# A change to a kernel

A Trainium2 kernel in raw Bass. Each change is traced through the code before it is run; then its result is given, and at the end why.

## The inputs

From the reference program:

~~~python
kernel_name = 'mk_xattn_ffn_d4_seqx_r8_e91ff7'
~~~

The reference program's inputs, by name, type and shape:

~~~text
x: float32 [128, 64, 128]
ctx_1024: float32 [128, 64, 128]
mask_Bx1xSxS2_if1: int32 [128, 1, 64, 64]
mask_Bx1x1xS2_bk0: bool [128, 1, 1, 64]
mask_Bx1xSxS2_ik1: int32 [128, 1, 64, 64]
mask_BxSxS2_ik1: int32 [128, 64, 64]
L0_xattn_W_q: float32 [128, 128]
L0_xattn_b_q: float32 [128]
L0_xattn_W_k: float32 [128, 128]
L0_xattn_b_k: float32 [128]
L0_xattn_W_v: float32 [128, 128]
L0_xattn_b_v: float32 [128]
L0_xattn_W_o: float32 [128, 128]
L0_xattn_b_o: float32 [128]
L0_ffn_gate_w: float32 [128, 8]
L0_ffn_gate_b: float32 [8]
L0_ffn_expert_w: float32 [8, 128, 128]
L0_ffn_expert_b: float32 [8, 128]
L1_xattn_Wq: float32 [128, 128]
L1_xattn_Wk: float32 [128, 128]
L1_xattn_Wv: float32 [128, 128]
L1_xattn_Wo: float32 [128, 128]
L1_xattn_rel_bias: float32 [16, 32]
L1_ffn_gate_w: float32 [2, 128]
L1_ffn_w1: float32 [2, 128, 512]
L1_ffn_b1: float32 [2, 512]
L1_ffn_w2: float32 [2, 512, 128]
L1_ffn_b2: float32 [2, 128]
L1_ffn_sw1: float32 [128, 512]
L1_ffn_sb1: float32 [512]
L1_ffn_sw2: float32 [512, 128]
L1_ffn_sb2: float32 [128]
L2_xattn_Wq: float32 [128, 128]
L2_xattn_bq: float32 [128]
L2_xattn_Wk: float32 [128, 128]
L2_xattn_bk: float32 [128]
L2_xattn_Wv: float32 [128, 128]
L2_xattn_bv: float32 [128]
L2_xattn_Wo: float32 [128, 128]
L2_xattn_bo: float32 [128]
L2_ffn_router_w: float32 [7, 128]
L2_ffn_routing_bias: float32 [7]
L2_ffn_sw1: float32 [352, 128]
L2_ffn_sw2: float32 [128, 352]
L2_ffn_sw3: float32 [352, 128]
L2_ffn_ew1: float32 [7, 352, 128]
L2_ffn_ew2: float32 [7, 128, 352]
L2_ffn_ew3: float32 [7, 352, 128]
L3_xattn_gamma: float32 [128]
L3_xattn_beta: float32 [128]
L3_ffn_Wq: float32 [4, 128, 128]
L3_ffn_bq: float32 [4, 128]
L3_ffn_Wk: float32 [4, 128, 128]
L3_ffn_bk: float32 [4, 128]
L3_ffn_Wv: float32 [4, 128, 128]
L3_ffn_bv: float32 [4, 128]
L3_ffn_Wg1: float32 [128, 128]
L3_ffn_bg1: float32 [128]
L3_ffn_Wg2: float32 [128, 4]
L3_ffn_bg2: float32 [4]
L3_ffn_Wo: float32 [128, 128]
L3_ffn_bo: float32 [128]
~~~

## The kernel

This version passes the check below. Parts that the changes do not touch are left out, as marked.

~~~python
from contextlib import ExitStack
import itertools
import math
import numpy as np
import concourse.bass as bass
from concourse import mybir
ALU = mybir.AluOpType
ACT = mybir.ActivationFunctionType
AX = mybir.AxisListType
F32 = mybir.dt.float32
F32R = mybir.dt.float32r
BF16 = mybir.dt.bfloat16
# ... lines 13 to 15 left out
S = 64
B2 = 2
H = 16
# ... lines 19 to 24 left out
def wait(eng, sem, n, last=None):
    if isinstance(n, int):
        if last is not None:
            n = min(n, last)
        if n <= 0:
            return
    eng.wait_ge(sem, n)
# ... lines 32 to 44 left out
def allocate(c, nc, ctx, NT):
# ... lines 46 to 53 left out
    c.ident_bf = c.sb("ident_bf", [P, P], BF16)
    c.head_of_row = c.sb("head_of_row", [P, 4])
    c.batch_of_row = c.sb("batch_of_row", [P, P], BF16)
def load_x(c, x_dram, parts, sems, rel=None, first=None):
# ... lines 58 to 61 left out
    with ExitStack() as ctx:
# ... lines 63 to 65 left out
        if rel:
            table = ctx.enter_context(c.nc.sbuf_tensor("rel_table", [H, 32], F32))
            line = ctx.enter_context(c.nc.sbuf_tensor("rel_line", [H, 2 * S], F32))
            flip = ctx.enter_context(c.nc.sbuf_tensor("rel_flip_f32", [P, P], F32))
# ... lines 70 to 81 left out
        def _(act):
            if rel:
                act.dma_start(table[:, :], rel["dram"]).then_inc(loaded, 16)
# ... lines 85 to 91 left out
        def _(pool):
# ... lines 93 to 96 left out
            run(pool.tensor_copy(c.ident_bf[:, :], c.ident[:, :]))
            run(pool.memset(c.head_of_row[:, :], 1.0))
            run(pool.memset(c.batch_of_row[:, :], 1.0))
# ... lines 100 to 105 left out
            for g in range(4):
                part = c.batch_of_row[32 * g:32 * g + 32, :]
# ... lines 108 to 111 left out
            if rel:
                run = chain(pool, flipped)
                run(pool.memset(flip[:, :], 0.0))
                for total in (S - 1, S - 1 + S, S - 1 + P):
                    run(pool.affine_select(out=flip[:, :], in_=flip[:, :], compare_op=ALU.not_equal, fill=1.0,
                                           base=-total, pattern=[[1, P]], channel_multiplier=1))
                run(pool.tensor_copy(rel["flip"][:, :], flip[:, :]))
                pool.wait_ge(lined, len(runs))
                pool.dma_start(rel["scratch"], line[:, :]).then_inc(written, 16)
# ... lines 121 to 124 left out
        def _(dve):
            if rel:
# ... lines 127 to 137 left out
def spread_relative(sp, rel, spread):
    for b in range(B2):
        sp.dma_start(rel["bias"][S * b:S * b + S, :, :],
                     bass.AP(rel["scratch"].tensor, 0, [[1, S], [2 * S, H], [1, S]])).then_inc(spread, 16)
def split_relative(pool, rel, spread, made):
    bias, high, parts = rel["bias"], rel["high"], rel["parts"]
# ... lines 144 to 149 left out
class Scales:
    def __init__(self, c, name, sems, den=None, times=None, tiles=None):
        self.tiles = slice(0, tiles or c.NT)
# ... lines 153 to 209 left out
def attention(c, name, sems, w, mask=None, key_mask=False, rel=None, scale=1.0, ctxT=None, q_bias=None, k_bias=None,
# ... lines 211 to 214 left out
    masked = mask is not None
    with ExitStack() as ctx:
        sb = lambda n, shape, dt=F32: ctx.enter_context(nc.sbuf_tensor(f"{name}_{n}", shape, dt))
        pb = lambda n, shape: ctx.enter_context(nc.psum_tensor(f"{name}_{n}", shape, F32))
# ... lines 219 to 232 left out
        PT = sb("probs_T", [P, 2, 8, P])
# ... lines 234 to 236 left out
        if masked:
# ... lines 238 to 240 left out
        psS = pb("S", [P, 4, 512])
# ... lines 242 to 247 left out
        mask_loaded = [sem(f"mask_loaded{r}") for r in range(RING)] if masked else []
        xhat_made, xT_done, xT_kept = sem("xhat_made"), sem("xT_done"), sem("xT_kept")
        qk_done, qk_kept, v_done, v_kept = sem("qk_done"), sem("qk_kept"), sem("v_done"), sem("v_kept")
        wide_made, mask_made, s_done = sem("wide_made"), sem("mask_made"), sem("s_done")
        max_made, less_made = sem("max_made"), sem("less_made")
# ... lines 253 to 264 left out
        if ready:
            others, CH = slice(ready, NT), 8
# ... lines 267 to 280 left out
        def _(sp):
            def step(i, r):
# ... lines 283 to 291 left out
                for u, s in at(i, r, 0):
# ... lines 293 to 295 left out
                    if masked:
                        wait(sp, mask_made, u - 3)
# ... lines 298 to 308 left out
                run_steps(sp, NT, DEPTH, RING, step)
                if ready:
                    sp.wait_ge(c.written, 16)
                for dst, src in late:
                    sp.dma_start(dst, src).then_inc(late_landed, 16)
                if late:
                    sp.wait_ge(late_landed, 16 * len(late))
                if split:
                    sp.wait_ge(split_stored, 16 * EXPERTS)
            else:
                for u in range(0, NT, GT):
                    sp.wait_ge(x_summed, u + GT)
                    sp.dma_start(out[u * P:(u + GT) * P, :].rearrange("(t p) d -> p t d", p=P), c.x[:, u:u + GT, :]
                                 ).then_inc(stored, 16)
                sp.wait_ge(stored, 16 * (NT // GT))
        @block.gpsimd
        def _(pool):
            if key_mask:
                pool.memset(M_raw[:, :, :, :], 1).then_inc(mask_filled, 1)
            pool.memset(Vb[:, :, :, :, :, :], 0.0).then_inc(zeroed, 1)
            pool.wait_ge(zeroed, 1)
            pool.memset(Vb[0:S, :, :, :, 0, DH:DH + 1], 1.0).then_inc(zeroed, 1)
            pool.memset(Vb[S:P, :, :, :, 1, DH:DH + 1], 1.0).then_inc(zeroed, 1)
            pool.wait_ge(zeroed, 3)
            def step(i, r):
                if masked:
                    for u, s in at(i, r, 2):
                        wait(pool, mask_loaded[s], turns(u, s, 64))
                        wait(pool, s_done, u - 3)
                if moe:
                    for u, s in at(i, r, 1):
                        wait(pool, xhat_made, u + 1)
                for u, s in at(i, r, 3):
                    wait(pool, qk_kept, u + 1)
                    wait(pool, s_done, u - 3)
                    pool.tensor_tensor(
                        wide[:, s],
                        flat[:, s, :].rearrange("p (b n) -> p b n", b=B2).unsqueeze(2).broadcast_to([P, B2, 4, S]),
                        c.head_of_row[:, :].unsqueeze(1).unsqueeze(3).broadcast_to([P, B2, 4, S]),
                        ALU.mult).then_inc(wide_made, 1)
                if not moe:
                    for u, s in at(i, r, 0):
                        wait(pool, xT_done, u - 3)
                        scales.ready(pool, u)
                        pool.tensor_scalar(xhat[:, s, :], c.x[:, u, :], c.rstd[:, bass.ds(u, 1)],
                                           c.nmr[:, bass.ds(u, 1)], ALU.mult, ALU.add).then_inc(xhat_made, 1)
                if ready and i == ready - 1:
                    wait(pool, rest_made, 1)
                if masked:
                    for u, s in at(i, r, 2):
                        pool.tensor_scalar(Mb[:, s], M_raw[:, s], 0.0, MASKED, ALU.is_equal, ALU.mult
                                           ).then_inc(mask_made, 1)
                if out_bias is not None:
                    for u, s in at(i, r, 1):
                        pool.tensor_tensor(c.x[:, u, :], c.x[:, u, :], out_bias, ALU.add).then_inc(x_based, 1)
                if split and i % 8 in (4, 5, 6) and i // 8 < EXPERTS:
                    e, q = i // 8, i % 8 - 4
                    piece = slice(q * PIECE, (q + 1) * PIECE)
                    if q == 0:
                        pool.wait_ge(raw_loaded, 16 * (e + 1))
                        wait(pool, split_stored, 16 * e)
                    pool.tensor_copy(halves[:, 0, piece], raw[:, piece]).then_inc(hi_made, 1)
                    pool.wait_ge(hi_made, 3 * e + q + 1)
                    pool.tensor_tensor(halves[:, 1, piece], raw[:, piece], halves[:, 0, piece], ALU.subtract
                                       ).then_inc(lo_made, 1)
            run_steps(pool, NT, DEPTH, RING, step)
            if gates:
                gate_constants(pool, gates, sem("gate_constants"), 4)
        @block.tensor
        def _(pe):
            def transposed(u, s, half):
                for gj in range(4):
                    h = 8 * half + 2 * gj
                    mm = pe.transpose(psPT[:, P * gj:P * gj + P],
                                      less[:, s % 2, h:h + 2, :].rearrange("p h k -> p (h k)"), c.ident[:, :])
                return mm
            def step(i, r):
                if isinstance(i, int) and 2 <= i < 6:
                    for _ in range(12):
                        pe.matmul(psO[:, 0:P], c.ident_bf[:, :], c.ident_bf[:, :], start=True, stop=True)
                for u, s in at(i, r, 4):
                    wait(pe, qk_kept, u + 2, NT)
# ... lines 391 to 397 stand in the diff
                    else:
                        for b in range(B2):
                            for h in range(2):
                                mm = pe.matmul(psQKV[S * h:S * h + S, 256 + S * b:256 + S * b + S].rearrange(
                                    "p (g d) -> p g d", d=DH), xT[:, s, b * S:b * S + S],
                                               Wc[:, s, b, 2 * P:3 * P].rearrange(
                                                   "k (g h d) -> k g h d", g=8, h=2)[:, :, h, :],
                                               start=b == 0, stop=True, skip_group_check=True)
# ... lines 406 to 434 stand in the diff
                    mm.then_inc(s_done, 1)
                for u, s in at(i, r, 1):
                    wait(pe, xhat_made, u + 1)
                    wait(pe, xT_kept, u)
                    wait(pe, x_summed, u - 6)
                    pe.transpose(psTY[:, 0:P], xhat[:, s, :], c.ident[:, :]).then_inc(xT_done, 1)
                for u, s in at(i, r, 7):
                    wait(pe, on_made, u + 1)
                    pe.transpose(psO[:, ON:ON + P], On[:, s, :], c.ident[:, :]).then_inc(oT_done, 1)
                for u, s in at(i, r, 5):
                    wait(pe, less_made, u + 1)
                    wait(pe, pt1_kept, u)
                    transposed(u, s, 0).then_inc(pt0_done, 1)
                for u, s in at(i, r, 2):
                    wait(pe, xT_kept, u + 1)
                    wait(pe, qk_kept, u)
                    wait(pe, v_kept, u - 1)
                    if not moe:
                        wait(pe, ctx_loaded[s], turns(u, s, 16))
                    if moe:
                        wait(pe, wc_made, u + 1)
                        for o in (0, P):
                            for b in range(B2):
                                mm = pe.matmul(psQKV[:, o + S * b:o + S * b + S], Wc[:, s, b, o:o + P],
                                               xT[:, s, S * b:S * b + S], start=o == 0 and b == 0, stop=True,
                                               skip_group_check=True)
                    else:
                        pe.matmul(psQKV[:, 0:P], w["q"][:, 0, :], xT[:, s, :], start=True, stop=True,
                                  skip_group_check=True)
                        mm = pe.matmul(psQKV[:, P:2 * P], w["k"][:, 0, :], ctx_sb[:, s, :], start=False, stop=True,
                                       skip_group_check=True)
                    mm.then_inc(qk_done, 1)
                for u, s in at(i, r, 6):
                    wait(pe, oT_kept, u)
                    wait(pe, v_kept, u + 1)
                    wait(pe, pt1_kept, u + 1)
                    for gj in range(8):
                        for q in (0, 2, 1, 3):
                            rows = slice(32 * q, 32 * q + 32)
                            mm = pe.matmul(psO[rows, 18 * gj:18 * gj + 18], PT[:, s % 2, gj, rows],
                                           Vb[:, s, q // 2, gj].rearrange("p h d -> p (h d)"),
                                           start=gj == 0, stop=True, skip_group_check=True,
                                           tile_position=(0, 32 * q))
                    mm.then_inc(o_done, 1)
                for u, s in at(i, r, 7):
                    wait(pe, oT_kept, u + 1)
                    wait(pe, xT_kept, u + 7, NT)
                    wait(pe, x_summed, u)
                    pe.matmul(psTY[:, Y:Y + P], oT[:, s, :], w["o"][:, :], start=True, stop=True,
                              skip_group_check=True).then_inc(y_done, 1)
                for u, s in at(i, r, 5):
                    wait(pe, pt0_kept, u + 1)
                    transposed(u, s, 1).then_inc(pt1_done, 1)
            run_steps(pe, NT, DEPTH, RING, step)
        @block.scalar
        def _(act):
            if scales:
                scales.scalar(act)
            def step(i, r):
                if moe:
                    for u, s in at(i, r, 0):
                        _, first_at = nc.values_load_multi_w_load_instructions(
                            moe["at"][0:1, 0, bass.ds(B2 * u, B2)], engines=(mybir.EngineType.Activation,),
                            min_val=0, max_val=3 * 3 * P, skip_runtime_bounds_check_because=IN_RANGE)
                for u, s in at(i, r, 4):
                    if isinstance(u, int) and u == 0:
                        act.wait_ge(zeroed, 3)
                    wait(act, v_done, u + 1)
                    wait(act, o_done, u - 3)
                    for h in range(2):
                        if not moe:
                            for b in range(B2):
                                last = act.activation(
                                    Vb[S * h:S * h + S, s, b, :, h, 0:DH],
                                    psQKV[S * b:S * b + S, 256:384].rearrange(
                                        "p (g h d) -> p h g d", g=8, h=2)[:, h], ACT.Copy)
                            continue
                        last = act.activation(
                            Vb[S * h:S * h + S, s, :, :, h, 0:DH],
                            psQKV[S * h:S * h + S, 256:384].rearrange("p (b g d) -> p b g d", b=B2, g=8), ACT.Copy)
                    last.then_inc(v_kept, 1)
                if moe:
                    for u, s in at(i, r, 0):
                        wait(act, wc_made, u - 3)
                        act.activation(Wa[:, s, 0, :], w_all[:, bass.ds(first_at[0], 3 * P)], ACT.Copy,
                                       scale=moe["two"][:, 0, bass.ds(B2 * u, 1)])
                for u, s in at(i, r, 7):
                    wait(act, oT_done, u + 1)
                    wait(act, y_done, u - 3)
                    if moe:
                        for b in range(B2):
                            last = act.activation(oT[:, s, S * b:S * b + S], psO[:, ON + S * b:ON + S * b + S],
                                                  ACT.Identity, bias=moe["v_bias"][:, bass.ds(B2 * u + b, 1)])
                        last.then_inc(oT_kept, 1)
                    elif v_bias_col is not None:
                        act.activation(oT[:, s, :], psO[:, ON:ON + P], ACT.Identity, bias=v_bias_col
                                       ).then_inc(oT_kept, 1)
                    else:
                        act.activation(oT[:, s, :], psO[:, ON:ON + P], ACT.Copy).then_inc(oT_kept, 1)
                if not moe:
                    for u, s in at(i, r, 1):
                        wait(act, xT_done, u + 1)
                        wait(act, qk_done, u - 3)
                        act.activation(xT[:, s, :], psTY[:, 0:P], ACT.Copy).then_inc(xT_kept, 1)
                for u, s in at(i, r, 5):
                    wait(act, o_done, u - 1)
                    wait(act, pt0_done, u + 1)
                    act.activation(PT[:, s % 2, 0:4, :].rearrange("p g n -> p (g n)"), psPT[:, :], ACT.Exp
                                   ).then_inc(pt0_kept, 1)
                for u, s in at(i, r, 2):
                    wait(act, qk_done, u + 1)
                    wait(act, s_done, u - 3)
                    wait(act, wide_made, u - 3)
                    qd, kd = still, flat
                    if moe:
                        for b in range(B2):
                            cols = slice(S * b, S * b + S)
                            act.activation(qd[:, s, cols], psQKV[:, cols], ACT.Identity, scale=scale,
                                           bias=moe["q_bias"][:, bass.ds(B2 * u + b, 1)])
                            last = act.activation(kd[:, s, cols], psQKV[:, P + S * b:P + S * b + S], ACT.Identity,
                                                  bias=moe["k_bias"][:, bass.ds(B2 * u + b, 1)])
                        last.then_inc(qk_kept, 1)
                    elif q_bias is not None:
                        scales.ready(act, u, True)
                        act.activation(qd[:, s, :], psQKV[:, 0:P], ACT.Identity, scale=scale, bias=q_bias)
                        act.activation(kd[:, s, :], psQKV[:, P:2 * P], ACT.Identity, bias=k_bias).then_inc(qk_kept, 1)
                    else:
                        act.activation(qd[:, s, :], psQKV[:, 0:P], ACT.Copy)
                        act.activation(kd[:, s, :], psQKV[:, P:2 * P], ACT.Copy).then_inc(qk_kept, 1)
                if moe:
                    for u, s in at(i, r, 0):
                        act.activation(Wa[:, s, 1, :], w_all[:, bass.ds(first_at[1], 3 * P)], ACT.Copy,
                                       scale=moe["two"][:, 0, bass.ds(B2 * u + 1, 1)]).then_inc(wa_made, 1)
                for u, s in at(i, r, 5):
                    wait(act, pt1_done, u + 1)
                    act.activation(PT[:, s % 2, 4:8, :].rearrange("p g n -> p (g n)"), psPT[:, :], ACT.Exp
                                   ).then_inc(pt1_kept, 1)
                for u, s in at(i, r, 0) if moe else ():
                    wait(act, xT_done, u - 3)
                    act.activation(xhat[:, s, :], c.x[:, u, :], ACT.Identity, bias=c.nmr[:, bass.ds(u, 1)],
                                   scale=c.rstd[:, bass.ds(u, 1)]).then_inc(xhat_made, 1)
            run_steps(act, NT, DEPTH, RING, step)
        @block.vector
        def _(dve):
            if scales:
                scales.vector(dve)
# ... lines 581 to 587 stand in the diff
                    for u, s in at(i, r, 1):
                        _, second_at = nc.values_load_multi_w_load_instructions(
                            moe["at"][0:1, 1, bass.ds(B2 * u, B2)], engines=(mybir.EngineType.DVE,),
                            min_val=0, max_val=3 * 3 * P, skip_runtime_bounds_check_because=IN_RANGE)
                        wait(dve, xT_done, u + 1)
                        wait(dve, v_done, u - 3)
                        dve.tensor_copy(xT[:, s, :], psTY[:, 0:P]).then_inc(xT_kept, 1)
# ... lines 595 to 601 stand in the diff
                                      ).then_inc(less_made, 1)
                if moe:
                    for u, s in at(i, r, 1):
                        wait(dve, wa_made, u + 1)
                        for b in range(B2):
                            last = dve.scalar_tensor_tensor(
                                out=Wc[:, s, b, :], in0=w_all[:, bass.ds(second_at[b], 3 * P)],
                                scalar=moe["two"][:, 1, bass.ds(B2 * u + b, 1)], in1=Wa[:, s, b, :],
                                op0=ALU.mult, op1=ALU.add)
                        last.then_inc(wc_made, 1)
                for u, s in at(i, r, 6):
                    wait(dve, o_done, u + 1)
                    wait(dve, oT_done, u - 3)
                    Ov = psO[:, 0:144].rearrange("p (h d) -> p h d", d=DH + 1)
                    dve.reciprocal(rden[:, s, :].unsqueeze(2), Ov[:, :, DH:DH + 1]).then_inc(rden_made, 1)
                    wait(dve, rden_made, u + 1)
                    dve.tensor_tensor(On[:, s, :].rearrange("p (h d) -> p h d", d=DH), Ov[:, :, 0:DH],
                                      rden[:, s, :].unsqueeze(2).broadcast_to([P, H, DH]), ALU.mult
                                      ).then_inc(on_made, 1)
                for u, s in at(i, r, 7):
                    wait(dve, y_done, u + 1)
                    if out_bias is not None:
                        wait(dve, x_based, u + 1)
                    dve.tensor_tensor(c.x[:, u, :], psTY[:, Y:Y + P], c.x[:, u, :], ALU.add).then_inc(x_summed, 1)
                if not moe:
                    for u, s in at(i, r, 7):
                        wait(dve, x_summed, u + 1)
                        dve.bn_stats(c.stats[:, u, :], c.x[:, u, :]).then_inc(stats_made, 1)
                if ready and isinstance(i, int):
                    for q in chunks_at.get(i, ()):
                        dve.wait_ge(c.landed[q], 16)
                        for t in range(q * CH, q * CH + CH):
                            dve.bn_stats(c.stats[:, t, :], c.x[:, t, :]).then_inc(rest_stats, 1)
                    if i == 8:
                        dve.wait_ge(rest_stats, NT - ready)
                        rest.moments(dve, 0, 0)
                        rest.between(dve, 0)
                    if i == 9:
                        rest.total(dve, 0)
                        rest.variance(dve, 0)
                    if i == 10:
                        rest.seed(dve, 0)
                        rest.squared(dve, 0, 0)
                    if i == 11:
                        rest.scaled(dve, 0, 0)
                        rest.refined(dve, 0, 0, 0)
                    if i == 12:
                        rest.squared(dve, 0, 1)
                        rest.scaled(dve, 0, 1)
                    if i == 13:
                        rest.refined(dve, 0, 0, 1)
                        rest.squared(dve, 0, 2)
                    if i == 14:
                        rest.scaled(dve, 0, 2)
                        rest.refined(dve, 0, 0, 2)
                        rest.shift(dve, 0, 0)
            run_steps(dve, NT, DEPTH, RING, step)
            if not moe:
                dve.wait_ge(stats_made, NT)
def linear_attention(c, name, sems, w, mask, scale, ctxT, q_bias, k_bias, v_bias, out_bias, times):
    nc, NT = c.nc, c.NT
    DEPTH = 8
    FILL = 1e-9
    with ExitStack() as ctx:
        sb = lambda n, shape, dt=F32: ctx.enter_context(nc.sbuf_tensor(f"{name}_{n}", shape, dt))
        pb = lambda n, shape: ctx.enter_context(nc.psum_tensor(f"{name}_{n}", shape, F32))
        sem = lambda n: sems(f"{name}_{n}")
        xhat, xT = sb("xhat", [P, RING, P]), sb("xT", [P, RING, P])
        ctx_sb = sb("ctxT", [P, RING, P])
        flat, still = sb("flat", [P, RING, P]), sb("still", [P, RING, P])
        wide = sb("wide", [P, RING, B2, 4, S])
        Vj = sb("Vj", [P, RING, 4 * (P + DH)])
        M_raw = sb("mask_raw", [P, RING, S], I32)
        W = sb("weights", [P, RING, H, S])
        X, mark = sb("X", [P, 2, P]), sb("mark", [P, 1])
        psS, psX = pb("S", [P, 4, 512]), pb("psX", [P, B2, 512])
        psTQK, psVY = pb("TQK", [P, 512]), pb("VY", [P, 512])
        Q, K, Y = P, 2 * P, P
        ctx_loaded = [sem(f"ctx_loaded{r}") for r in range(RING)]
        mask_loaded = [sem(f"mask_loaded{r}") for r in range(RING)]
# ... lines 682 to 722 left out
        def _(pe):
            def step(i, r):
                if isinstance(i, int) and 1 <= i < 5:
                    for _ in range(24):
                        pe.matmul(psX[:, 0, 0:P], c.ident_bf[:, :], c.ident_bf[:, :], start=True, stop=True)
                for u, s in at(i, r, 5):
                    wait(pe, w_made, u + 1)
                for u, s in at(i, r, 4):
                    wait(pe, wide_made, u + 1)
                    for g in range(4):
                        for b in range(B2):
                            mm = pe.matmul(psS[S * b:S * b + S, g, 0:256],
# ... lines 735 to 737 left out
                    mm.then_inc(s_done, 1)
# ... lines 739 to 764 left out
                for u, s in at(i, r, 5):
                    if u >= NT - 3:
                        wait(pe, v_kept, u + 1)
                    for j in range(4):
                        for g in range(4):
                            for b in range(B2):
                                mm = pe.matmul(psX[32 * g:32 * g + 32, b, 0:S],
# ... lines 772 to 775 left out
                    mm.then_inc(pv_done, 1)
# ... lines 777 to 804 left out
        def _(dve):
            scales.vector(dve)
            def step(i, r):
                for u, s in at(i, r, 4):
# ... lines 809 to 812 left out
                    dve.copy_predicated(W[:, s].rearrange("p (g j) n -> p g j n", j=4),
                                        M_raw[:, s, :].unsqueeze(1).unsqueeze(1).broadcast_to([P, 4, 4, S]),
                                        psS[:, :, 0:256].rearrange("p g (j n) -> p g j n", n=S)).then_inc(w_made, 1)
# ... lines 816 to 868 left out
class Front:
    def __init__(self, c, name, ctx, sems, extra=0):
# ... lines 871 to 873 left out
        self.xh = ctx.enter_context(nc.sbuf_tensor(name + "_xh", [P, 2, N4], F32R))
        self.xl = ctx.enter_context(nc.sbuf_tensor(name + "_xl", [P, 2, N4], F32R))
        self.psT = ctx.enter_context(nc.psum_tensor(name + "_psT", [P, N4], F32))
# ... lines 877 to 910 left out
WIDE = 32
# ... lines 912 to 915 left out
def four_rows(pe, psR, wide, xT):
    for j in range(GT):
        mm = pe.matmul(psR[WIDE * j:WIDE * j + WIDE, 0:P], wide[:, :], xT[:, P * j:P * j + P], start=True, stop=True,
                       skip_group_check=True, tile_position=(0, WIDE * j))
    return mm
def gate_logits(c, name, sems, gate, bias, E, r):
    nc, NT, NG = c.nc, c.NT, c.NT // GT
    with ExitStack() as ctx:
        xT = ctx.enter_context(nc.sbuf_tensor(name + "_xT", [P, 2, N4], F32))
        wide = ctx.enter_context(nc.sbuf_tensor(name + "_wide", [P, WIDE], F32))
        rowsT = ctx.enter_context(nc.sbuf_tensor(name + "_rowsT", [P, 2, P], F32))
        psT = ctx.enter_context(nc.psum_tensor(name + "_psT", [P, 2, N4], F32))
        psR = ctx.enter_context(nc.psum_tensor(name + "_psR", [P, N4], F32))
# ... lines 929 to 1008 left out
def chosen_gates(c, name, sems, k, gate, bias, expert_w, expert_b, rel, E=8, THRESHOLD=0.1):
# ... lines 1010 to 1013 left out
    with ExitStack() as ctx:
# ... lines 1015 to 1018 left out
        psT = ctx.enter_context(nc.psum_tensor(name + "_psT", [P, 2, N4], F32))
        psL = ctx.enter_context(nc.psum_tensor(name + "_psL", [P, NC, N4], F32))
        psR = ctx.enter_context(nc.psum_tensor(name + "_psR", [P, N4], F32))
# ... lines 1022 to 1026 left out
        l_done, added, peaked, less_made, ex_made = (sem(n) for n in ("l_done", "added", "peaked", "less", "ex"))
# ... lines 1028 to 1040 left out
        def _(sp):
# ... lines 1042 to 1046 left out
            if rel:
                spread_relative(sp, rel, spread)
            sp.wait_ge(b_landed, 16 * CG * GT)
        @block.gpsimd
        def _(pool):
# ... lines 1052 to 1062 left out
            if rel:
                split_relative(pool, rel, spread, rel_made)
        @block.scalar
        def _(act):
            scales.scalar(act)
            for i in range(STEPS):
# ... lines 1069 to 1086 left out
                for q in chunk(i, CG + 4):
                    wait(act, less_made, q + 1)
# ... lines 1089 to 1119 left out
        def _(dve):
            scales.vector(dve)
            run = chain(dve, gates)
            for i in range(STEPS):
# ... lines 1124 to 1136 left out
                for q in chunk(i, CG + 3):
# ... lines 1138 to 1144 left out
                    dve.tensor_tensor(L, L, R.unsqueeze(2).broadcast_to([P, CT, E]), ALU.subtract
                                      ).then_inc(less_made, 1)
# ... lines 1147 to 1162 left out
def soft_moe(c, name, sems, k, later, E=8, HALF=4):
    nc, NT = c.nc, c.NT
    NP, CT = NT // 2, P // E
    with ExitStack() as ctx:
        sem = lambda n: sems(f"{name}_{n}")
        psA = ctx.enter_context(nc.psum_tensor(name + "_psA", [P, 2, HALF, P], F32))
        psD = ctx.enter_context(nc.psum_tensor(name + "_psD", [P, 4, HALF, P], F32))
        psB = ctx.enter_context(nc.psum_tensor(name + "_psB", [P, 2, GT, P], F32))
        parts = ctx.enter_context(nc.sbuf_tensor(name + "_parts", [P, 4, HALF, P], F32))
# ... lines 1172 to 1184 left out
        def _(pe):
            for t in range(NT):
                p, u, tok = t // 2, t // GT, slice(P * t, P * t + P)
                if t % GT == 0:
                    rows = slice(GT * E * (u % 4), GT * E * (u % 4) + GT * E)
                    wait(pe, bias_summed, u - 1)
                    pe.matmul(psB[:, u % 2].rearrange("p t n -> p (t n)"), k.wT[rows, t // CT, :],
                              k.eb[rows].rearrange("p t n -> p (t n)"), start=True, stop=True).then_inc(bias_done, 1)
# ... lines 1193 to 1208 left out
        def _(pool):
            for p in range(NP + 1):
                if p < NP:
                    two = slice(2 * (p % 2), 2 * (p % 2) + 2)
# ... lines 1213 to 1257 left out
def routed_relu(c, name, sems, gd, w1, b1, w2, out_bias, sorted_x=None, HC=4):
    nc, NT, NG = c.nc, c.NT, c.NT // GT
    UNITS = 3 * HC
    with ExitStack() as ctx:
        f = Front(c, name, ctx, sems)
        sb = lambda n, shape, dt=F32: ctx.enter_context(nc.sbuf_tensor(f"{name}_{n}", shape, dt))
        pb = lambda n, shape: ctx.enter_context(nc.psum_tensor(f"{name}_{n}", shape, F32))
# ... lines 1265 to 1288 left out
        def _(pe):
            def second(u, s, q):
# ... lines 1291 to 1293 left out
                mm = products(pe, psY[:, s, :], w2[0][:, q, :], w2[1][:, q, :], hh[:, q % 3, :], hl[:, q % 3, :],
                              first=q == 0, last=q == UNITS - 1)
                mm.then_inc(used, 1)
            def step(i, r):
                for q in range(UNITS):
# ... lines 1299 to 1311 left out
                    for u, s in at(i, r, 2):
                        if q < 3:
                            second(u, s, q + UNITS - 3)
                        if q == 4:
                            wait(pe, y_kept, u + 1)
                            wait(pe, summed, u * GT)
                            for k in range(GT):
                                mm = pe.transpose(psO[:, P * k:P * k + P], ysb[:, s, P * k:P * k + P],
                                                  c.ident[:, :])
                            mm.then_inc(o_done, 1)
# ... lines 1322 to 1423 left out
def clear_sorted(sp, sorted_x, zero, spare, cleared, PARTS=4):
    rows = sorted_x.shape[0] // PARTS
    for n in range(PARTS):
        sp.dma_start(sorted_x[n * rows:(n + 1) * rows, 0:P].rearrange("(t p) d -> p t d", p=P),
                     zero[:, :].unsqueeze(1).broadcast_to([P, rows // P, P])).then_inc(cleared, 16)
# ... lines 1429 to 1431 left out
def route_tokens(c, name, sems, r, E):
# ... lines 1433 to 1435 left out
    with ExitStack() as ctx:
# ... lines 1437 to 1442 left out
        before, one = sb("before", [P, P], BF16), sb("one", [P, P], BF16)
# ... lines 1444 to 1446 left out
        need, rows = sb("need", [P, E]), sb("rows", [P, E + 1])
# ... lines 1448 to 1486 left out
        def _(dve):
# ... lines 1488 to 1514 left out
            run(dve.tensor_scalar(rows[:, :], r.start[:, :], float(N4), None, ALU.mult))
            run(dve.tensor_tensor(mine, mine, rows[:, 0:E].unsqueeze(1).broadcast_to([P, NT, E]), ALU.add))
# ... lines 1517 to 1539 left out
def swiglu(c, name, sems, r, IP, E):
# ... lines 1541 to 1546 left out
    with ExitStack() as ctx:
        f = Front(c, name, ctx, sems, 1)
        sb = lambda n, shape, dt=F32: ctx.enter_context(nc.sbuf_tensor(f"{name}_{n}", shape, dt))
        pb = lambda n, shape: ctx.enter_context(nc.psum_tensor(f"{name}_{n}", shape, F32))
# ... lines 1551 to 1639 left out
        def _(pe):
            def step(i, r_):
                for q in range(IC):
                    for u, s in at(i, r_, 2):
# ... lines 1644 to 1651 left out
                        for ps, o in ((psA, 0), (psG, IP)):
                            cols = slice(o + q * P, o + q * P + P)
                            mm = products(pe, ps[:, z, :], wu_h[:, cols], wu_l[:, cols], f.xh[:, s, :], f.xl[:, s, :])
                        mm.then_inc(a_done, 1)
                    for u, s in at(i, r_, 3):
# ... lines 1657 to 1660 left out
                        cols = slice(2 * IP + q * P, 2 * IP + q * P + P)
                        products(pe, psY[:, s, :], wu_h[:, cols], wu_l[:, cols], hh[:, q, :], hl[:, q, :],
                                 first=q == 0, last=q == IC - 1).then_inc(used, 1)
                    if q == 1:
                        for u, s in at(i, r_, 1):
# ... lines 1666 to 1668 left out
                            for k in range(GT):
                                src = f.xhat[:, s, k, 0:P] if routed(u) else r.xhat[:, own_tiles(u) * GT + k, 0:P]
                                mm = pe.transpose(f.psT[:, P * k:P * k + P], src, c.ident[:, :])
                            mm.then_inc(f.xT_done, 1)
                        for u, s in at(i, r_, 4):
                            wait(pe, y_kept, u + 1)
                            wait(pe, o_kept, u)
                            for k in range(GT):
                                mm = pe.transpose(psO[:, P * k:P * k + P], yT[:, s, P * k:P * k + P], c.ident[:, :])
                            mm.then_inc(o_done, 1)
# ... lines 1679 to 1796 left out
def gather_attention(c, name, sems, r, ctx_dram, ctxT, mask, gamma, beta, scale):
# ... lines 1798 to 1804 left out
    with ExitStack() as octx:
        o_all = octx.enter_context(nc.sbuf_tensor(name + "_o_all", [P, NT, P + 1], F32))
        with ExitStack() as ctx:
            sb = lambda n, shape, dt=F32: ctx.enter_context(nc.sbuf_tensor(f"{name}_{n}", shape, dt))
            pb = lambda n, shape: ctx.enter_context(nc.psum_tensor(f"{name}_{n}", shape, F32))
# ... lines 1810 to 1820 left out
            psX, psS, psP, psO = (pb("X", [P, 2, 512]), pb("S", [P, 2, 512]), pb("P", [P, 2, 512]),
# ... lines 1822 to 1914 left out
            def _(pe):
                pe.wait_ge(ones_made, 1)
                pe.wait_ge(apart_made, B2)
                for i in range(NT + LAST):
# ... lines 1919 to 1922 left out
                    for u, s in at(i, 14):
# ... lines 1924 to 1927 left out
                        pe.matmul(psS[:, u % 2, 0:P], c.ident_bf[:, :], mb[:, u // GR % 2, u % GR, :],
                                  start=True, stop=False, skip_group_check=True)
                        pe.matmul(psS[:, u % 2, 0:P], xT[:, s, :], kT[:, s, :],
# ... lines 1931 to 1942 left out
            def _(act):
                for i in range(NT + 40):
                    for u, s in at(i, 15):
                        wait(act, max_made, u + 1)
                        wait(act, pT_done, u - 3)
                        act.activation(pr[:, s, :], psS[:, u % 2, 0:P], ACT.Exp, bias=less[:, s:s + 1]
# ... lines 1949 to 1975 left out
            def _(dve):
                for i in range(NT + 54):
# ... lines 1978 to 2023 left out
                    for u, s in at(i, 14):
                        wait(dve, s_done, u + 1)
                        wait(dve, p_made, u - 3)
                        dve.tensor_reduce(less[:, s:s + 1], psS[:, u % 2, 0:P], AX.X, ALU.max, negate=True
# ... lines 2028 to 2034 left out
                    for u, n in group_at(i, 11):
                        wait(dve, m_loaded, 16 * (n + 1))
                        wait(dve, s_done, u - GR)
                        for b in range(B2):
                            own = slice(S * b, S * b + S)
# ... lines 2040 to 2072 left out
def gate_constants(pool, moe, made, E):
# ... lines 2074 to 2076 left out
    for b in range(B2):
        for half in range(B2):
            run(pool.memset(moe["mean_of"][S * half:S * half + S, b:b + 1], 1.0 / S if half == b else 0.0))
# ... lines 2080 to 2083 left out
def mixture_gates(c, name, sems, wg1, bg1, wg2, bg2, bias_w, moe, scale, E=4, TOP_K=2):
    nc, NT = c.nc, c.NT
    NB = B2 * NT
    with ExitStack() as ctx:
        sb = lambda n, shape, dt=F32: ctx.enter_context(nc.sbuf_tensor(f"{name}_{n}", shape, dt))
        pb = lambda n, shape: ctx.enter_context(nc.psum_tensor(f"{name}_{n}", shape, F32))
        sem = lambda n: sems(f"{name}_{n}")
        mean_of, every, mean_rstd, earlier, place = (moe[n] for n in ("mean_of", "every", "mean_rstd", "earlier",
                                                                       "place"))
        K4 = NT // 4
        mean_nmr = sb("mean_nmr", [P, 4, K4, B2])
        rows, pooled, hidden = sb("pooled_rows", [P, P]), sb("pooled", [P, NB]), sb("hidden", [P, NB])
# ... lines 2096 to 2158 left out
        def _(pe):
# ... lines 2160 to 2163 left out
            for t in range(NT):
                q = t % 4
                mm = pe.matmul(psP[32 * q:32 * q + 32, 0:P], mean_rstd[:, 32 * t:32 * t + 32], c.x[:, t, :],
                               start=False, stop=t >= NT - 4, skip_group_check=True, tile_position=(0, 32 * q))
            mm.then_inc(pooled_done, 1)
            pe.wait_ge(rows_kept, 1)
            pe.transpose(psW[:, 0:P], rows[:, :], c.ident[:, :]).then_inc(turned, 1)
# ... lines 2171 to 2175 left out
            for j, where in enumerate((first, last)):
                mm = pe.matmul(psA[:, j * NB:(j + 1) * NB], where[:, 0:1].broadcast_to([NB, P]), c.ident[0:NB, 0:NB],
                               start=True, stop=True, skip_group_check=True)
            mm.then_inc(at_spread, 1)
            pe.wait_ge(two_made, 1)
            for j in range(2):
                mm = pe.matmul(psP[:, j * NB:(j + 1) * NB], two[:, j:j + 1].broadcast_to([NB, P]),
                               c.ident[0:NB, 0:NB], start=True, stop=True, skip_group_check=True)
            mm.then_inc(two_spread, 1)
# ... lines 2185 to 2187 left out
            for j in range(3):
                mm = pe.matmul(psB[:, j * P:j * P + NB], bias_w[:, j, :], wT[:, :], start=j == 0, stop=True,
                               skip_group_check=True)
            mm.then_inc(pe_done, 1)
        @block.scalar
        def _(act):
            act.wait_ge(pooled_done, 1)
            act.activation(rows[:, :], psP[:, 0:P], ACT.Copy).then_inc(rows_kept, 1)
# ... lines 2196 to 2218 left out
def program(nc, a, out, NT, stages):
    with ExitStack() as outer:
# ... lines 2221 to 2232 left out
        def stage(name):
# ... lines 2234 to 2237 left out
            def take(n, shape, src, dt=F32):
                t = sb(n, shape, dt)
                parts.append((t[tuple(slice(None) for _ in shape)], src))
# ... lines 2241 to 2247 left out
        def early(name):
# ... lines 2249 to 2252 left out
            def take(n, shape, src, dt=F32):
                t = sb(n, shape, dt)
                parts.append((t[tuple(slice(None) for _ in shape)], src))
# ... lines 2256 to 2267 left out
        if "L1a" in stages:
            sb, take, parts = early("L1a")
            w = projections(take, "L1_xattn_W{}")
            rel = {"flip": sb("flip", [P, P], F32R), "parts": sb("rel_parts", [P, H, S], F32R),
# ... lines 2272 to 2274 left out
            L1a_set = (w, rel)
# ... lines 2276 to 2299 left out
        if "L2f" in stages:
# ... lines 2301 to 2307 left out
            sorted_x = nc.dram_tensor("sorted_x", [GROUPS * N4, P + 1], F32, kind="Internal").ap()
# ... lines 2309 to 2330 left out
                   "earlier": sb("earlier", [B2 * NT, E, E]), "place": sb("place", [B2 * NT, E])}
# ... lines 2332 to 2354 left out
        if "L1a" in stages:
            free_semaphores()
            w, rel = L1a_set
            if "L0f" not in stages:
                with ExitStack() as pctx:
# ... lines 2360 to 2362 left out
                    def _(sp):
                        spread_relative(sp, rel, spread)
                    @block.gpsimd
                    def _(pool):
                        split_relative(pool, rel, spread, rel_made)
            attention(c, "L1a", sems, w, mask=a["mask1"], key_mask=True, rel=rel, ctxT=a["ctx_T"],
# ... lines 2369 to 2449 left out
def layout(inp):
# ... lines 2451 to 2466 left out
    I = inp["L2_ffn_sw1"].shape[0]
    IC = -(-I // P)
    rows = []
    for w1, w3, w2 in [*zip(inp["L2_ffn_ew1"], inp["L2_ffn_ew3"], inp["L2_ffn_ew2"]),
# ... lines 2471 to 2473 left out
        rows.append(np.concatenate([*up, down], axis=1))
    d["L2_ffn_w"] = np.concatenate(rows, axis=0)
# ... lines 2476 to 2488 left out
~~~

## The check

Each version is built for the chip and then run in the instruction-level simulator with its race detector on. The run must end, and the outputs must be finite and agree with the reference within bounds. A version can fail by a data race, a semaphore race, a deadlock, NaN or inf, wrong values, a read of memory that it has not written, or a refusal by the build. The simulator fills memory that was never written with NaN and refuses most reads of bytes that still belong to an earlier tile.

## Change 1, to the kernel above

~~~diff
--- before.py
+++ after.py
@@ -391,7 +391,7 @@
                     wait(pe, v_kept, u)
                     if masked:
                         wait(pe, mask_made, u + 1)
-                        wait(pe, less_made, u)
+                        wait(pe, less_made, u - 1)
                     if not moe:
                         mm = pe.matmul(psQKV[:, 256:384], ctx_sb[:, s, :], w["v"][:, 0, :], start=True, stop=True,
                                        skip_group_check=True)
@@ -406,29 +406,30 @@
                     mm.then_inc(v_done, 1)
                 for u, s in at(i, r, 4):
                     if not masked:
-                        wait(pe, less_made, u)
+                        wait(pe, less_made, u - 1)
+                    half = slice(256 * (s % 2), 256 * (s % 2) + 256)
                     if rel is not None:
                         for g in range(4):
-                            pe.matmul(psS[:, g, 0:256], rel["flip"][:, :],
+                            pe.matmul(psS[:, g, half], rel["flip"][:, :],
                                       rel["parts"][:, 4 * g:4 * g + 4, :].rearrange("p h k -> p (h k)"),
                                       start=True, stop=True, skip_group_check=True)
                     if masked:
                         for g in range(4):
                             rows = slice(32 * g, 32 * g + 32)
                             if key_mask:
-                                pe.matmul(psS[:, g, 0:256], c.batch_of_row[rows, :],
+                                pe.matmul(psS[:, g, half], c.batch_of_row[rows, :],
                                           Mb[rows, s, 0, :].unsqueeze(1).broadcast_to([32, 4, S]),
                                           start=rel is None, stop=True, skip_group_check=True)
                                 continue
                             for q in range(4):
-                                pe.matmul(psS[32 * q:32 * q + 32, g, 0:256], c.ident_bf[rows, rows],
+                                pe.matmul(psS[32 * q:32 * q + 32, g, half], c.ident_bf[rows, rows],
                                           Mb[rows, s, q, :].unsqueeze(1).broadcast_to([32, 4, S]),
                                           start=True, stop=True, skip_group_check=True,
                                           tile_position=(32 * g, 32 * q))
                     wait(pe, wide_made, u + 1)
                     for g in range(4):
                         for b in range(B2):
-                            mm = pe.matmul(psS[S * b:S * b + S, g, 0:256],
+                            mm = pe.matmul(psS[S * b:S * b + S, g, half],
                                            still[32 * g:32 * g + 32, s, S * b:S * b + S],
                                            wide[32 * g:32 * g + 32, s, b].rearrange("p j n -> p (j n)"),
                                            start=not masked, stop=True, skip_group_check=True)
@@ -581,7 +582,7 @@
             def step(i, r):
                 for u, s in at(i, r, 4):
                     wait(dve, s_done, u + 1)
-                    S4 = psS[:, :, 0:256].rearrange("p g (j k) -> p g j k", k=S)
+                    S4 = psS[:, :, 256 * (s % 2):256 * (s % 2) + 256].rearrange("p g (j k) -> p g j k", k=S)
                     dve.tensor_reduce(mx[:, s, :].rearrange("p (g j) -> p g j", j=4), S4, AX.X, ALU.max
                                       ).then_inc(max_made, 1)
                 if moe:
@@ -595,7 +596,7 @@
                 for u, s in at(i, r, 4):
                     wait(dve, max_made, u + 1)
                     wait(dve, pt1_done, u - 1)
-                    S4 = psS[:, :, 0:256].rearrange("p g (j k) -> p g j k", k=S)
+                    S4 = psS[:, :, 256 * (s % 2):256 * (s % 2) + 256].rearrange("p g (j k) -> p g j k", k=S)
                     mx4 = mx[:, s, :].rearrange("p (g j) -> p g j", j=4)
                     dve.tensor_tensor(less[:, s % 2].rearrange("p (g j) k -> p g j k", j=4), S4,
                                       mx4.unsqueeze(3).broadcast_to([P, 4, 4, S]), ALU.subtract
~~~

### Trace

1. The diff, hunk by hunk.
   - PE stage 4, before the V matmul: `wait(pe, less_made, u)` becomes `u - 1`, masked case.
   - PE stage 4, before the scores: the same change for the unmasked case. A new `half` selects columns 0:256 or 256:512 by `s % 2`.
   - The relative-bias, key-mask, full-mask and score matmuls write `psS[..., g, half]` instead of `0:256`.
   - DVE `tensor_reduce` reads the chosen half of psS.
   - DVE `tensor_tensor` subtract, which makes `less`, reads the chosen half of psS.
   - No new buffer or semaphore appears.

2. Geometry. `psS = pb("S", [P, 4, 512])` is F32, so each g occupies 512 * 4 = 2048 bytes, one full bank. Columns 0:256 are bytes 0..1023 of bank g and 256:512 are bytes 1024..2047 of the same bank g. The two halves therefore double-buffer the addresses but not the banks. Both halves lie in bounds, and each matmul output stays inside one bank with 256 columns.

3. Parity of the slot. Is `s % 2` the same for writer and reader, and does it alternate? Both engines take `u, s` from `at(i, r, 4)` for the same tile. The lines of `at` are left out, but the unchanged code already uses `less[:, s % 2]` and `PT[:, s % 2, ...]` as two alternating buffers, and waits of the form `s_done, u - 3` fit a four-slot ring. Tile 0 has half 0, tile 1 half 1, tile 2 half 0, tile 3 half 1, tile 4 half 0 again. The selected halves match.

4. Same-address reuse. Does tile u overwrite scores still being read? The last user of its half is tile u-2. `wait(pe, less_made, u - 1)` means that tiles 0..u-2 have finished their subtraction. For u=2 the count is 1, so tile 0 is done; for u=10 it is 9, so tile 8 is done; for u=NT-1 it is NT-2, so tile NT-3 is done. For u=0 and u=1 the helper returns without a wait and each half is fresh. The subtraction follows the reduction through `wait(dve, max_made, u + 1)`, so both reads are covered. There is no byte overlap between tiles.

5. Accumulation bits. Does `start=True` on one half spoil the other? The Trainium skill's PSUM page says that such a matmul clears written bits over the whole bank on the quadrants written, while data stays. PE issues all matmuls of tile u-1 before those of tile u, so no accumulation group is open in the other half. Within tile u with `rel`, the flip matmul starts, the key mask has `start=False`, and the scores have `start=not masked` = False: all accumulate on that half. In the full-mask case, four quadrant writes start and the scores accumulate. In the unmasked case, b=0 writes partitions 0:64 and b=1 writes 64:128, in separate quadrants. Sums stay right.

6. Bank sharing. May PE write bank g in one half while DVE reads the other half? Tile u-1's scores end with `mm.then_inc(s_done, 1)`, making the count u. DVE waits for it, then reads all four banks twice: for the maximum and for the subtraction. The latter increments `less_made` to u. PE now starts tile u after `less_made >= u - 1`, which is one short of the end of that subtraction. The skill's PSUM page states that a TensorE write and a VectorE read on one bank and quadrant at once are a collision, even at disjoint columns.

7. Is the missing edge supplied by another wait? Take u=5, PE step i=9.
   - In step 8 PE issues tile 4's scores (`s_done` 5), then stage 5 for tile 3: `wait(pe, less_made, 4)`. That is tile 3's subtraction, not tile 4's.
   - Stage 5's second half for tile 3 waits `pt0_kept` 4, which rests on tile 3's transposes.
   - Stage 6 for tile 2 waits `v_kept` 3 and `pt1_kept` 3; stage 7 in that step handles tile 1, with `on_made` 2.
   - In step 9, stage 4 for tile 5 waits `qk_kept` 7 (tile 6). ACT makes that in its step 8, after tile 3's `pt0_done`. It needs nothing of tile 4's `less`.
   - `v_kept` 5 is ACT's stage 4 for tile 4, which needs `v_done` 5 and `o_done` 2.
   - `mask_made` 6 comes from Pool with `s_done` 2; `wide_made` 6 needs `qk_kept` 6 and `s_done` 2.
   - In the moe case `xT_kept` 7 comes from DVE's stage 1 in its step 7, before tile 4's subtraction.
   None implies `less_made >= 5`. The old wait with u=5 did exactly that, and it is the edge that was removed.

8. First and last trips. At u=1 the new wait is for 0 and vanishes: PE may write half 1 of all four banks while DVE reduces or subtracts tile 0 in half 0. At u=NT-1 the wait covers only tile NT-3's read, so tile NT-2's reads are unordered with it. The overlap exists on every trip after tile 0. Is it also likely in time? DVE streams 4 * 256 = 1024 fp32 elements per partition from PSUM twice at one per cycle, more than 2 µs by the skill's figures, while PE's work between is a few dozen short matmuls with waits on older tiles.

9. Does the surrounding code treat a bank as exclusive? In psTY, the transpose into 0:P carries `wait(pe, x_summed, u - 6)`, guarding DVE's read of the separate columns Y:Y+P. The Y matmul carries `wait(pe, xT_kept, u + 7, NT)`, guarding the read of 0:P. Those waits protect disjoint columns of one bank; the new psS scheme has no such guard.

10. Deadlock and values. The changed waits are only weaker, so no new cycle of waits arises. `less[:, s % 2]` is still guarded by `wait(dve, pt1_done, u - 1)`. No unwritten half is read, since `s_done` u+1 follows writes over all 128 partitions of that half. These suspicions close.

11. Weighing. Addresses, parity and accumulation hold. What remains is PE writing banks 0..3 of psS for tile u without an order against DVE's reads of the same banks for tile u-1, in the first attention stage already at tile 1. The forecast is a PSUM bank conflict reported by the race detector, before any value can be compared.

Verdict before the run: it fails with a data race (chance of passing: 6 in 100).

### Result

The version failed with a data race.

~~~text
PsumBankConflict: PSUM bank conflict (core 0): PE WRITE(L0a_S) and the earlier DVE READ(L0a_S) both use PSUM bank 0, partitions 0-31, and nothing orders them: the earlier instruction is DVE instruction #78 and engine PE is only synchronized with DVE instructions through #52.
Prior Instruction I-8585 : DVE TensorTensor wait:S[L0a_max_made]>=1 out=[dt.float32@L0a_less_max_set:[[2048, 128], [1, 1024]]] in=[dt.float32@L0a_S_set:[[2048, 128], [512, 4], [1, 256]], dt.float32@L0a_mx_set:[[64, 128], [1, 16], [0, 64]]] op=AluOpType.subtract  update:S[L0a_less_made]++1
Current Instruction I-1333 :  PE Matmult out=[dt.float32@L0a_S_set+256:[[2048, 32], [1, 256]]] in=[dt.bfloat16@L0a_mask_bias_set+256:[[1024, 32], [0, 4], [1, 64]], dt.bfloat16@ident_bf_set:[[128, 32], [1, 32]]] start_tensor_calc=True stop_tensor_calc=True tile_size=(32, 32) tile_position=(0, 0) 
~~~

## Trying a fix

Steps 6 and 8 found it: DVE #78, tile 0's subtract, reads bank 0; PE, synchronized only through #52, writes tile 1's mask at `L0a_S+256`. Restoring `less_made` would lose the overlap, so alternate tiles need disjoint bank pairs, with row tiles sharing a bank ordered.

~~~diff
--- before.py
+++ after.py
@@ -250,5 +250,5 @@
         qk_done, qk_kept, v_done, v_kept = sem("qk_done"), sem("qk_kept"), sem("v_done"), sem("v_kept")
         wide_made, mask_made, s_done = sem("wide_made"), sem("mask_made"), sem("s_done")
-        max_made, less_made = sem("max_made"), sem("less_made")
+        max_made, less_made, pair_done = sem("max_made"), sem("less_made"), sem("pair_done")
         pt0_done, pt1_done, pt0_kept, pt1_kept = sem("pt0_done"), sem("pt1_done"), sem("pt0_kept"), sem("pt1_kept")
         o_done, rden_made, on_made = sem("o_done"), sem("rden_made"), sem("on_made")
@@ -408,31 +408,36 @@
                     if not masked:
                         wait(pe, less_made, u - 1)
-                    half = slice(256 * (s % 2), 256 * (s % 2) + 256)
-                    if rel is not None:
-                        for g in range(4):
-                            pe.matmul(psS[:, g, half], rel["flip"][:, :],
-                                      rel["parts"][:, 4 * g:4 * g + 4, :].rearrange("p h k -> p (h k)"),
-                                      start=True, stop=True, skip_group_check=True)
-                    if masked:
-                        for g in range(4):
-                            rows = slice(32 * g, 32 * g + 32)
-                            if key_mask:
-                                pe.matmul(psS[:, g, half], c.batch_of_row[rows, :],
-                                          Mb[rows, s, 0, :].unsqueeze(1).broadcast_to([32, 4, S]),
-                                          start=rel is None, stop=True, skip_group_check=True)
-                                continue
-                            for q in range(4):
-                                pe.matmul(psS[32 * q:32 * q + 32, g, half], c.ident_bf[rows, rows],
-                                          Mb[rows, s, q, :].unsqueeze(1).broadcast_to([32, 4, S]),
-                                          start=True, stop=True, skip_group_check=True,
-                                          tile_position=(32 * g, 32 * q))
-                    wait(pe, wide_made, u + 1)
-                    for g in range(4):
-                        for b in range(B2):
-                            mm = pe.matmul(psS[S * b:S * b + S, g, half],
-                                           still[32 * g:32 * g + 32, s, S * b:S * b + S],
-                                           wide[32 * g:32 * g + 32, s, b].rearrange("p j n -> p (j n)"),
-                                           start=not masked, stop=True, skip_group_check=True)
-                    mm.then_inc(s_done, 1)
+                    for side in range(2):
+                        half = slice(256 * side, 256 * side + 256)
+                        places = [(g, 2 * (s % 2) + g // 2) for g in (side, side + 2)]
+                        if side == 1:
+                            wait(pe, pair_done, u + 1)
+                        if rel is not None:
+                            for g, bank in places:
+                                pe.matmul(psS[:, bank, half], rel["flip"][:, :],
+                                          rel["parts"][:, 4 * g:4 * g + 4, :].rearrange("p h k -> p (h k)"),
+                                          start=True, stop=True, skip_group_check=True)
+                        if masked:
+                            for g, bank in places:
+                                rows = slice(32 * g, 32 * g + 32)
+                                if key_mask:
+                                    pe.matmul(psS[:, bank, half], c.batch_of_row[rows, :],
+                                              Mb[rows, s, 0, :].unsqueeze(1).broadcast_to([32, 4, S]),
+                                              start=rel is None, stop=True, skip_group_check=True)
+                                    continue
+                                for q in range(4):
+                                    pe.matmul(psS[32 * q:32 * q + 32, bank, half], c.ident_bf[rows, rows],
+                                              Mb[rows, s, q, :].unsqueeze(1).broadcast_to([32, 4, S]),
+                                              start=True, stop=True, skip_group_check=True,
+                                              tile_position=(32 * g, 32 * q))
+                        if side == 0:
+                            wait(pe, wide_made, u + 1)
+                        for g, bank in places:
+                            for b in range(B2):
+                                mm = pe.matmul(psS[S * b:S * b + S, bank, half],
+                                               still[32 * g:32 * g + 32, s, S * b:S * b + S],
+                                               wide[32 * g:32 * g + 32, s, b].rearrange("p j n -> p (j n)"),
+                                               start=not masked, stop=True, skip_group_check=True)
+                        mm.then_inc(s_done if side == 1 else pair_done, 1)
                 for u, s in at(i, r, 1):
                     wait(pe, xhat_made, u + 1)
@@ -583,6 +588,6 @@
                 for u, s in at(i, r, 4):
                     wait(dve, s_done, u + 1)
-                    S4 = psS[:, :, 256 * (s % 2):256 * (s % 2) + 256].rearrange("p g (j k) -> p g j k", k=S)
-                    dve.tensor_reduce(mx[:, s, :].rearrange("p (g j) -> p g j", j=4), S4, AX.X, ALU.max
+                    S4 = psS[:, 2 * (s % 2):2 * (s % 2) + 2, :].rearrange("p g (j k) -> p g j k", k=S)
+                    dve.tensor_reduce(mx[:, s, :].rearrange("p (g j) -> p g j", j=8), S4, AX.X, ALU.max
                                       ).then_inc(max_made, 1)
                 if moe:
@@ -597,8 +602,8 @@
                     wait(dve, max_made, u + 1)
                     wait(dve, pt1_done, u - 1)
-                    S4 = psS[:, :, 256 * (s % 2):256 * (s % 2) + 256].rearrange("p g (j k) -> p g j k", k=S)
-                    mx4 = mx[:, s, :].rearrange("p (g j) -> p g j", j=4)
-                    dve.tensor_tensor(less[:, s % 2].rearrange("p (g j) k -> p g j k", j=4), S4,
-                                      mx4.unsqueeze(3).broadcast_to([P, 4, 4, S]), ALU.subtract
+                    S4 = psS[:, 2 * (s % 2):2 * (s % 2) + 2, :].rearrange("p g (j k) -> p g j k", k=S)
+                    mx4 = mx[:, s, :].rearrange("p (g j) -> p g j", j=8)
+                    dve.tensor_tensor(less[:, s % 2].rearrange("p (g j) k -> p g j k", j=8), S4,
+                                      mx4.unsqueeze(3).broadcast_to([P, 2, 8, S]), ALU.subtract
                                       ).then_inc(less_made, 1)
                 if moe:
~~~

Adjacent tiles use banks 0-1 and 2-3, so `less_made >= u - 1` covers every earlier read of the pair. Head order survives as two banks of eight. Each bank's first group finishes accumulating before `pair_done` admits the second, whose start may then clear the bits. That wait also separates row tiles. The risks are one more semaphore per attention stage, against an unprinted allocation, and a hidden dependence on the old count; both seem small. Chance of passing: 84 in 100.

The patched version passed the check.

The run confirms that the race is gone; the patched version was not run on a chip. The patch cures the fault: adjacent tiles' scores use disjoint bank pairs, so PE need not wait for the previous tile's subtraction. It gives up the column split between tiles and running all four `g` together: PE waits on `pair_done` halfway through each tile. No run tested that wait alone, so its need is not proven here.

## Why change 1 failed

The PSUM page's rule, quoted in step 6, decides: the guard goes by bank and quadrant, not by address. Before the change, `wait(pe, less_made, u)` kept every `psS` write behind the previous tile's last read. A chip that overlaps the two raises `PSUM_COLLISION` and mostly returns wrong data to the reader (not run). The same page has software order writes of different row tiles to one bank.

The trace in hindsight. Right cause; steps 6 to 8 decided it. Step 7 is false in one count: ACT's stage 4 for tile 4 "needs `v_done` 5 and `o_done` 2"; `wait(act, o_done, u - 3)` gives 1. Step 7 also leaves out the strongest moe edge: stage 7 for tile 1 waits `xT_kept` 8, which DVE makes after tile 4's reduction but before its subtraction, so the subtraction stays unordered. Step 8's "waits on older tiles" is also inexact: between the scores of two tiles PE also waits on newer ones, in stage 1 (`xhat_made`) and stage 2 (`xT_kept`), though none of these waits orders the subtraction. The separate `Y` columns in step 9 and the `at` stepping in steps 3 and 7 rest on left-out lines. The failing run settles tile 1's pair on bank 0; it did not reach the later tiles. The patched version keeps the loosened wait and passes, since adjacent tiles no longer share a bank; tiles two apart still do, and the loosened wait orders those.

To carry over. When a PSUM buffer is split into alternating column ranges and a reader wait is loosened by one tile, check whether the ranges share a bank and quadrant. If they do, the accesses of two engines to them need an order even at disjoint columns; here the PE write must come after the previous tile's last DVE read. Otherwise place adjacent tiles in different banks or quadrants.
